# A change to a kernel

A Trainium2 kernel in raw Bass. Each change is traced through the code before it is run; then its result is given, and at the end why.

## The inputs

From the reference program:

~~~python
kernel_name = 'mk_adj_preln_d2_adj_r2_1492f6'
_drawn_inputs = setup_inputs
def setup_inputs(seed: int=0):
    np.random.seed(seed)
    _w = jnp.asarray
    def _rec_inputs():
        import jax
        import jax.numpy as jnp
        _gk = jax.random.key(seed)
        x = -0.0005207 + 1.001 * jax.random.normal(jax.random.fold_in(_gk, 1), (8192, 128), jnp.float32)
        _a = jax.random.bernoulli(jax.random.fold_in(_gk, 2), 0.000244141, (8192, 8192))
        _a = jnp.logical_or(_a, jnp.swapaxes(_a, -1, -2))
        _a = jnp.logical_or(_a, jnp.eye(8192, dtype=bool))
        _af = _a.astype(jnp.float32)
        adj = _af
        return (x, adj)
    x, adj = _rec_inputs()
    def _L0_gnn_setup():
        import jax, jax.numpy as jnp
        import numpy as np
        NEG_INF = -9000000000000000.0
        ALPHA = 0.2
        key = jax.random.key(seed)
        ks = jax.random.split(key, 8)
        N, F = (4096, 128)
        h = jax.random.normal(ks[0], (N, F), dtype=jnp.float32)
        adj = jax.random.randint(ks[1], (N, N), 0, 2).astype(jnp.float32)
        W = jax.random.normal(ks[2], (F, F), dtype=jnp.float32) * 0.05
        a = jax.random.normal(ks[3], (2 * F, 1), dtype=jnp.float32) * 0.05
        w_ih = jax.random.normal(ks[4], (3 * F, F), dtype=jnp.float32) * 0.05
        w_hh = jax.random.normal(ks[5], (3 * F, F), dtype=jnp.float32) * 0.05
        b_ih = jax.random.normal(ks[6], (3 * F,), dtype=jnp.float32) * 0.05
        b_hh = jax.random.normal(ks[7], (3 * F,), dtype=jnp.float32) * 0.05
        return {'h': h, 'adj': adj, 'W': W, 'a': a, 'w_ih': w_ih, 'w_hh': w_hh, 'b_ih': b_ih, 'b_hh': b_hh}
    _L0_gnn_all = _L0_gnn_setup()
    _L0_gnn_in = {k: v for k, v in _L0_gnn_all.items() if k in ('W', 'a', 'w_ih', 'w_hh', 'b_ih', 'b_hh')}
    del _L0_gnn_all
    def _L1_gnn_setup():
        import jax, jax.numpy as jnp
        import numpy as np
        N_NODES = 8192
        D_FEAT = 128
        key = jax.random.key(seed)
        k1, k2, k3 = jax.random.split(key, 3)
        x = jax.random.normal(k1, (N_NODES, D_FEAT), dtype=jnp.float32)
        adj_matrix = jax.random.uniform(k2, (N_NODES, N_NODES), dtype=jnp.float32) / N_NODES
        W = jax.random.normal(k3, (D_FEAT, D_FEAT), dtype=jnp.float32) / np.sqrt(D_FEAT)
        b = jnp.zeros((D_FEAT,), dtype=jnp.float32)
        return {'x': x, 'adj_matrix': adj_matrix, 'W': W, 'b': b}
    _L1_gnn_all = _L1_gnn_setup()
    _L1_gnn_in = {k: v for k, v in _L1_gnn_all.items() if k in ('W', 'b')}
    del _L1_gnn_all
    return {'x': x, 'adj': adj, 'L0_gnn_W': _L0_gnn_in['W'], 'L0_gnn_a': _L0_gnn_in['a'], 'L0_gnn_w_ih': _L0_gnn_in['w_ih'], 'L0_gnn_w_hh': _L0_gnn_in['w_hh'], 'L0_gnn_b_ih': _L0_gnn_in['b_ih'], 'L0_gnn_b_hh': _L0_gnn_in['b_hh'], 'L1_gnn_W': _L1_gnn_in['W'], 'L1_gnn_b': _L1_gnn_in['b']}
def setup_inputs(seed=0):
    import zlib
    import numpy as np
    out = dict(_drawn_inputs(seed))
    spreads = {'L1_gnn_b': (0.0, 0.1)}
    factors = {'L0_gnn_a': 8.0, 'L0_gnn_b_hh': 4.693}
    for name, (base, spread) in spreads.items():
        noise = np.random.default_rng([zlib.crc32(name.encode()), seed]).standard_normal(out[name].shape)
        drawn = base * np.exp(spread * noise) if base else spread * noise
        out[name] = jnp.asarray(drawn.astype(out[name].dtype))
    for name, factor in factors.items():
        out[name] = (out[name] * factor).astype(out[name].dtype)
    return out
~~~

## The kernel

This version passes the check below. Parts that the changes do not touch are left out, as marked.

~~~python
from contextlib import ExitStack
import concourse.bass as bass
from concourse import mybir
N = 8192
F = 128
P = 128
NT = N // P
CH = 2048
NC = N // CH
GC = 512
NG = N // GC
GPC = CH // GC
# ... lines 13 to 16 left out
SLOPE = 0.2
# ... lines 18 to 22 left out
EPS = 1e-5
RW = 256
NS = N // RW
JC = 16
CS = NT // JC
TW = F + 1
TC = 2 * TW + 2
TSCALE = 2048.0
MARK = 0.5
SPREAD = 12.0
WNORM = 2.0
WSCALE = 64.0
# ... lines 35 to 41 stand in the diff
LATE = CS + 25
BY_DVE = 6
# ... lines 44 to 51 left out
AX = mybir.AxisListType
# ... lines 53 to 55 left out
        def sem(name):
            return outer.enter_context(nc.semaphore(name))
# ... lines 58 to 62 left out
def binary_adjacency(nc, sem, redo, xb, adjb, w, wt, a, wiht, whht, b_ih, b_hh, w1t, b1, out):
    ctx = ExitStack()
    with ctx:
        def sb(name, shape, dt=f32):
            return ctx.enter_context(nc.sbuf_tensor(name, shape, dt))
# ... lines 68 to 70 left out
        WG = sb("WG", [P, NT, F + 3])
        X = [sb(f"X{b}", [P, JC * RW]) for b in range(2)]
        M = sb("M", [P, 2 * CS, JC * RW // 4], u32)
        Y = [sb(f"Y{b}", [P, JC * RW // 4], u32) for b in range(2)]
        AE = sb("AE", [P, 4, TC])
        JK = sb("JK", [P, 8 * TW])
        R = sb("R", [P, 8, RW])
        X1, XT, HS, HT = [[R[:, i, :], R[:, j, :]] for i, j in ((0, 1), (5, 2), (6, 3), (7, 4))]
# ... lines 79 to 85 left out
        h2n = sb("h2n", [P, RW])
        h2T = sb("h2T", [P, RW])
# ... lines 88 to 108 stand in the diff
        kt = sb("kt", [P, 4])
        nz = sb("nz", [P, NS // 2, 2 * CS + 2])
# ... lines 111 to 118 stand in the diff
        hTq += [Y[1][:, k * 512:(k + 1) * 512].bitcast(f32) for k in range(2)]
        GS = WG[:, :, :].rearrange("p t f -> p (t f)")[:, 0:NT * F].bitcast(f16).rearrange("p (t f) -> p t f", f=2 * F)
        PB = [AEf[:, 0:8 * TW].rearrange("p (j f) -> p j f", f=TW),
              JK[:, :].rearrange("p (j f) -> p j f", f=TW)]
        YW = [X[0][:, :].bitcast(u32), X[1][:, :].bitcast(u32)]
# ... lines 124 to 126 left out
        junk = JK[:, 0:JC * RW // 4].bitcast(u8)
# ... lines 128 to 130 left out
        Z = [Mf[:, b * JC * RW:(b + 1) * JC * RW] for b in range(2)]
        stx = JK[:, 0:NT * 6].rearrange("p (t k) -> p t k", k=6)
        mvx = JK[:, 400:400 + NT * 2].rearrange("p (t k) -> p t k", k=2)
# ... lines 134 to 139 stand in the diff
        dmb = rzf[:, 0:P]
        wraw = R[:, 1:4, :].rearrange("p r f -> p (r f)")
# ... lines 142 to 148 left out
        sq0 = kt[:, 2:4]
# ... lines 150 to 156 left out
        y_d = nc.dram_tensor("mask_bytes", [NS, P, CS, JC * RW // 4], u32).ap()
        b_d = nc.dram_tensor("bias_parts", [3, 5, F], bf16).ap()
        x1_d = nc.dram_tensor("x_after_gat", [P, NT, F], f32).ap()
        ACC = ps("ACC", 4 * 512)
        bank = [ACC[:, b * 512:(b + 1) * 512] for b in range(4)]
        A = [[bank[2 * m + t] for m in range(2)] for t in range(2)]
        A3 = [ACC[:, m * 1024:(m + 1) * 1024].rearrange("p (t f) -> p t f", f=512) for m in range(2)]
        TG = ps("TG")
        GP = ps("GP", 1024)
        GQ = ps("GQ")
        TGh = TG[:, 0:RW].bitcast(f16).rearrange("p (k f) -> p k f", f=RW)
        GP3 = GP[:, :].rearrange("p (t f) -> p t f", f=512)
        GQ3 = GQ[:, 0:RW].rearrange("p (t f) -> p t f", f=F)
        WB = bank
        TP = [TG, GQ]
        PH2 = bank
        w_in, b_in, wt_in = sem("w_in"), sem("b_in"), sem("wt_in")
        p_x = [sem(f"p_x{q}") for q in range(8)]
        p_id, p_one, p_bias, p_wa, p_ab = sem("p_id"), sem("p_one"), sem("p_bias"), sem("p_wa"), sem("p_ab")
# ... lines 176 to 180 left out
        p_dm, p_dmt, p_k, p_sq, p_exp = (sem(n) for n in ("p_dm", "p_dmt", "p_k", "p_sq", "p_exp"))
        p_nd = sem("p_nd")
        t_p, t_hi, t_lo = sem("t_p"), sem("t_hi"), sem("t_lo")
# ... lines 184 to 189 stand in the diff
        c_st = [sem(f"c_st{b}") for b in range(2)]
        c_y, c_cnt, c_ua, c_ud, c_m1, c_m2, c_pe = (
# ... lines 192 to 197 left out
        g_a, g_1, g_b, g_2, d_rh, d_tmp, g_3 = (sem(n) for n in ("g_a", "g_1", "g_b", "g_2", "d_rh", "d_tmp", "g_3"))
        d_u, d_x1, d_st, d_mv, d_ve, g_rs, d_h2 = (
            sem(n) for n in ("d_u", "d_x1", "d_st", "d_mv", "d_ve", "g_rs", "d_h2"))
# ... lines 201 to 206 left out
        k_v, k_all, k_say, k_df = sem("k_v"), sem("k_all"), sem("k_say"), sem("k_df")
        def wait(eng, s, value):
            if not isinstance(value, int) or value > 0:
                eng.wait_ge(s, value)
        def each_row_block(eng, slot, last=0):
# ... lines 212 to 215 left out
                    slot(k * 2 + u, u, k)
            for g in range(NS - 2 * last, NS):
# ... lines 218 to 225 stand in the diff
            return M[:, CS + c, :]
        def rows(words, jj):
            return words.bitcast(f8)[:, jj * RW:(jj + 1) * RW]
        with nc.Block() as block:
            @block.sync
            def _(sp):
# ... lines 232 to 234 left out
                for dst, src in ((brow[0:1, :], b_ih[2 * F:3 * F].rearrange("(r c) -> r c", c=F)),
# ... lines 236 to 239 left out
                    sp.dma_start(dst, src).then_inc(b_in, 16)
                sp.wait_ge(p_x[7], 16)
                for k in range(16):
# ... lines 243 to 247 left out
                    if k in (7, 15):
                        b = k // 15
                        sp.dma_start(X[b][:, :], adjb[b, :, :]).then_inc(c_in[b], 16)
                    if k == 9:
                        sp.wait_ge(p_bias, 8)
                        for part in range(3):
                            sp.dma_start(b_d[part, :, :], bpart[part]).then_inc(b_in, 16)
                sp.wait_ge(p_sq, 3)
                sp.dma_start(s_d, srow).then_inc(p_sout, 16)
# ... lines 257 to 265 stand in the diff
                    sp.wait_ge(p_htout[b], 64)
                s_all = s_d.rearrange("t p -> (t p)").rearrange("(o n) -> o n", o=1)
                def s_load(g, u):
                    sp.dma_start(SB[u][:, :], s_all[:, bass.ts(g, RW)].to_broadcast([P, RW])).then_inc(s_in[u], 16)
                def x1_store(q, u):
                    sp.wait_ge(d_x1, q + 1)
                    sp.dma_start(x1_d[:, bass.ts(q, 2), :], X1[u].rearrange("p (t f) -> p t f", f=F)).then_inc(
                        x_out[u], 16)
                def rows_load(q, u):
                    wait(sp, d_x1, q - 1)
# ... lines 276 to 280 left out
                def slot(g, u, k):
                    for c in range(CS):
                        b = c % 2
                        if in_range(g, 0):
                            sp.wait_ge(c_y, g * CS + c + 1)
                            sp.dma_start(y_d[g, :, c, :], Y[b][:, :]).then_inc(c_st[b], 16)
                            if not (isinstance(g, int) and g == NS - 1 and c > 1):
                                if not (isinstance(g, int) and g == 0):
                                    sp.wait_ge(c_cnt, (g - 1) * CS + c + 1)
                                sp.dma_start(X[b][:, :], adjb[g * CS + c + 2, :, :]).then_inc(c_in[b], 16)
                        if c == 3 and in_range(g, 2):
                            x1_store(g - 2, u)
                        if c == 3 and in_range(g, 0):
                            rows_load(g, u)
                        if c == 1 and in_range(g, 0) and not (isinstance(g, int) and g == NS - 1):
# ... lines 296 to 333 left out
                    sp.wait_ge(q_out[u], NS // 2 * 16)
            @block.gpsimd
# ... lines 336 to 343 stand in the diff
                nc.gpsimd.memset(bhid, 0.0).then_inc(p_bias, 1)
                pool.wait_ge(p_id, 1)
# ... lines 346 to 349 left out
                def deviation(q):
                    pool.wait_ge(p_sd, q + 1)
                    at = slice(q * 8, q * 8 + 8)
                    nc.gpsimd.tensor_tensor(rsx[:, at], sdx[:, at], half[:, 0:1].to_broadcast([P, 8]), ALU.pow).then_inc(
# ... lines 354 to 359 stand in the diff
                nc.gpsimd.tensor_scalar(brow[0:4, :], brow[0:4, :], WSCALE, None, ALU.mult).then_inc(p_bias, 1)
                src = [brow] + bres
# ... lines 362 to 372 left out
                nc.gpsimd.tensor_copy(GW[:, 0, :, :], wrawv).then_inc(p_bias, 1)
                pool.wait_ge(p_bias, 10)
                nc.gpsimd.tensor_tensor(GW[:, 1, :, :], wrawv, GW[:, 0, :, :], ALU.subtract).then_inc(p_bias, 1)
                pool.wait_ge(p_id, 2)
                nc.gpsimd.tensor_copy(identh[:, :], ident[:, :]).then_inc(p_bias, 1)
                def slot(g, u, k):
# ... lines 379 to 388 stand in the diff
            @block.scalar
            def _(act):
# ... lines 391 to 398 left out
                def column(k):
                    act.wait_ge(p_tr, k + 1)
                    wait(act, p_htout[k % 4], k // 4 * 16)
                    nc.scalar.activation(hTq[k % 4], TP[k % 2][:, :], ACT.Relu).then_inc(p_ht, 1)
                def features(k):
                    act.wait_ge(p_wh, k + 1)
                    nc.scalar.activation(
                        WG[:, k * 4:k * 4 + 4, 0:F + 2].rearrange("p (b t) f -> p b t f", t=2),
# ... lines 407 to 413 stand in the diff
                        ins = nc.scalar.activation(H[:, t, :], H[:, t, :], ACT.Identity, bias=nmx[:, t:t + 1],
                                                   scale=rsx[:, t:t + 1])
# ... lines 416 to 421 left out
                features(15)
                act.wait_ge(p_sb, 1)
# ... lines 424 to 434 stand in the diff
                        act.wait_ge(b_in, 128)
                    j, m = i // 2 * 8, i % 2
                    nc.scalar.activation(TB[:, j:j + 8, m, 0:TW], PB[i % 2], ACT.Copy).then_inc(t_hi, 1)
                def sign_mask(g, u, k, c):
                    if c == 0:
                        if isinstance(g, int) and g == 0:
                            act.wait_ge(p_nd, 2)
                            act.wait_ge(p_hout, 128)
                        else:
# ... lines 444 to 450 stand in the diff
                        j = c * JC + jj
                        ins = nc.scalar.activation(rows(mask1(c), jj), SB[u][:, :], ACT.Sigmoid, scale=STEEP,
                                                   bias=dsteep[:, j:j + 1], saturate=False)
                    ins.then_inc(c_ua, 1)
                def count(g, u, k, c):
                    act.wait_ge(c_in[c % 2], (k * 4 + u * 2 + c // 2 + 1) * 16)
                    if isinstance(g, int) and g == 1 and c == 0:
                        act.wait_ge(t_lo, 16)
                    wait(act, c_cnt, (g - 1) * CS + c)
                    at = u * CS + c
                    nc.scalar.activation(junk[:, 0:SEEN], X[c % 2][:, 0:SEEN].bitcast(u32), ACT.Sign,
                                         accum_out=nz[:, bass.ds(k, 1), at:at + 1].rearrange("p k c -> p (k c)")).then_inc(
                                             c_cnt, 1)
                def evacuate(q, m):
# ... lines 465 to 468 left out
                    wait(act, d_hp, q)
                    nc.scalar.activation(AE[:, 2 * m:2 * m + 2, 0:2 * TW], A3[m][:, :, 0:2 * TW], ACT.Copy).then_inc(
                        e_ev[m], 1)
                def gate_sigmoids(q):
                    act.wait_ge(g_b, q + 1)
                    wait(act, d_x1, q)
                    nc.scalar.activation(rz[:, :, :], GP3[:, :, F:3 * F], ACT.Sigmoid,
                                         scale=1.0 / WSCALE).then_inc(g_2, 1)
# ... lines 477 to 482 stand in the diff
                def normed_columns(q):
                    act.wait_ge(g_c, q + 1)
                    nc.scalar.activation(h2T[:, :], TG[:, RW:2 * RW], ACT.Relu).then_inc(g_4, 1)
                def projected_high(q):
                    act.wait_ge(g_d, q + 1)
                    nc.scalar.activation(GS[:, bass.ts(q, 2), 0:F], GQ3, ACT.Copy, scale=GSCALE).then_inc(g_5, 1)
                def slot(g, u, k):
                    main = in_range(g, 0)
                    first = isinstance(g, int) and g == 0
                    final = isinstance(g, int) and g == NS - 1
                    for c in range(CS):
                        if main:
                            if first:
                                for i in range(4 * c, 4 * c + 2):
                                    table_high(i)
# ... lines 498 to 503 stand in the diff
                            if in_range(g, 2):
                                gate_sigmoids(g - 2)
                        if c == 2:
                            if in_range(g, 1):
                                evacuate(g - 1, 1)
                            if in_range(g, 3):
# ... lines 510 to 515 stand in the diff
                                    count(g, u, k, c + 1)
                            elif c == CS - 1 and not final:
                                count(g + 1, 1 - u, k + u, 0)
                        if c == 1 and in_range(g, 1):
# ... lines 520 to 524 left out
                def ones_sum(t):
                    act.wait_ge(q_half, 16 + t + 1)
                    wait(act, q_sum, 16 + t)
                    nc.scalar.activation(junk8, halves[t % 2], ACT.Copy, accum_out=cy[:, t:t + 1]).then_inc(q_sum, 1)
                def late_load(n):
                    if n < CS:
                        act.dma_start(Z[n % 2], adjb[n, :, :]).then_inc(c_in[n % 2], 16)
                    else:
                        first = CS + (n - CS) * GROUP
                        last = min(first + GROUP, NS * CS)
                        act.dma_start(Z[n % 2][:, 0:(last - first) * (JC * RW - SEEN)].rearrange(
                            "p (c k) -> p c k", k=JC * RW - SEEN),
                            adjb[first:last, :, SEEN:JC * RW].rearrange("c p k -> p c k")).then_inc(c_in[n % 2], 16)
                def late_count(n):
                    act.wait_ge(c_in[n % 2], (NS * 2 + n // 2 + 1) * 16)
                    act.wait_ge(c_cnt, COUNTED + n)
                    k, at = (0, n) if n < CS else ((n - CS) % 16, 2 * CS + (n - CS) // 16)
                    parts = min(GROUP, NS * CS - CS - (n - CS) * GROUP)
                    cols = JC * RW if n < CS else parts * (JC * RW - SEEN)
                    nc.scalar.activation(junk[:, 0:cols], Z[n % 2][:, 0:cols].bitcast(u32), ACT.Sign,
                                         accum_out=nz[:, k:k + 1, at:at + 1].rearrange("p k c -> p (k c)")).then_inc(
# ... lines 546 to 556 left out
            def _(dve):
# ... lines 558 to 570 left out
                def normalised(q):
                    dve.wait_ge(p_rs, q + 1)
                    at = slice(q * 8, q * 8 + 8)
# ... lines 574 to 599 left out
                def ones_of(g, u, k, c):
                    dve.wait_ge(c_in[c % 2], (k * 4 + u * 2 + c // 2 + 1) * 16)
                    wait(dve, c_st[c % 2], (k * 4 + u * 2 + c // 2) * 16)
                    wait(dve, c_m2, g * CS + c - 1)
                    if isinstance(g, int) and g == 0 and c == 1:
# ... lines 605 to 607 left out
                    nc.vector.tensor_scalar(Y[c % 2][:, :].bitcast(f8), X[c % 2][:, :], 1.0, MARK, ALU.is_equal, ALU.mult,
# ... lines 609 to 612 left out
                dcol = WG[:, :, 1:2].rearrange("p t f -> p (t f)")
                nc.vector.tensor_reduce(bad[:, 6:7], dcol, AX.X, ALU.max).then_inc(p_dm, 1)
                nc.vector.tensor_scalar(sq, scol, GRAIN, GRAIN, ALU.add, ALU.subtract).then_inc(p_sq, 1)
                dve.wait_ge(p_dm, 1)
                nc.vector.tensor_scalar(dmb, ones[:, :], bad[:, 6:7], None, ALU.mult).then_inc(p_dm, 1)
                nc.vector.tensor_reduce(bad[:, 5:6], dcol, AX.X, ALU.min)
                nc.vector.tensor_scalar(nd[:, :], dcol, -1.0, None, ALU.mult)
                nc.vector.tensor_scalar(dq, dcol, GRAIN, GRAIN, ALU.add, ALU.subtract).then_inc(p_nd, 1)
# ... lines 621 to 623 left out
                nc.vector.tensor_reduce(kt[:, 2:3], GP[:, 0:P], AX.X, ALU.max).then_inc(p_k, 1)
                dve.wait_ge(p_k, 1)
                nc.vector.tensor_scalar(kt[:, 0:1], kt[:, 2:3], -1.0, None, ALU.mult)
                nc.vector.tensor_scalar(kt[:, 1:2], kt[:, 2:3], -SLOPE, None, ALU.mult).then_inc(p_k, 1)
                nc.vector.tensor_scalar(sk, scol, kt[:, 2:3], 0.0, ALU.add, ALU.max).then_inc(p_sq, 1)
                nc.vector.tensor_copy(srow, GP[0:NT, P:2 * P]).then_inc(p_sq, 1)
                def table_product(i):
# ... lines 631 to 637 stand in the diff
                        dve.wait_ge(t_sc, 2)
                    wait(dve, t_lo, i - 1)
                    j, m = i // 2 * 8, i % 2
                    by = (bt, dt_)[m][:, j:j + 8].rearrange("p (j o) -> p j o", o=1).to_broadcast([P, 8, TW])
                    nc.vector.tensor_tensor(PB[i % 2], WG[:, j:j + 8, 2:F + 3], by, ALU.mult).then_inc(t_p, 1)
# ... lines 643 to 647 left out
                def compare(g, u, k, c):
                    if c == 0:
# ... lines 650 to 656 stand in the diff
                    ins.then_inc(c_ud, 1)
                def combine(g, c):
                    wait(dve, c_ud, (g - 1) * CS + c + 1)
# ... lines 660 to 662 left out
                    if isinstance(g, int) and g == 0 and c == 0:
# ... lines 664 to 666 left out
                def gate_step(qh, u, n, q):
                    halving, gating = qh is not None, q is not None
                    if halving:
                        dve.wait_ge(g_in[u], (n + 1) * 48)
                        wait(dve, g_b, qh)
                        dve.sem_inc(turn, 1)
                        nc.vector.tensor_copy(HH[:, 0, :], HT[u]).then_inc(d_hh, 1)
                    if gating:
                        dve.wait_ge(g_2, q + 1)
                        wait(dve, g_3, q)
                        nc.vector.tensor_tensor(tmp[:, :, :], rz[:, :, 0:F], GP3[:, :, 3 * F:4 * F], ALU.mult).then_inc(
# ... lines 678 to 681 left out
                    if gating:
                        dve.wait_ge(d_rh, q + 1)
                        nc.vector.tensor_tensor(tmp[:, :, :], tmp[:, :, :], GP3[:, :, 0:F], ALU.add).then_inc(d_tmp, 1)
# ... lines 685 to 800 left out
                def finish(t, u, b, n):
# ... lines 802 to 805 left out
                    wait(dve, q_o, t)
                    dve.wait_ge(q_x[u], (n + 1) * 16)
                    nc.vector.scalar_tensor_tensor(low, sums[:, :, F:2 * F], 1.0 / (GSCALE * MARK),
                                                   XT[u].rearrange("p (t f) -> p t f", f=F), ALU.mult,
                                                   ALU.add).then_inc(q_lo, 1)
                    dve.wait_ge(q_lo, t + 1)
                    wait(dve, q_out[u], n * 16)
                    nc.vector.scalar_tensor_tensor(to, sums[:, :, 0:F], 1.0 / (GSCALE * MARK), low, ALU.mult,
                                                   ALU.add).then_inc(q_o, 1)
                def examine():
                    gh = GS[:, :, 0:F]
                    nc.vector.tensor_reduce(bad[:, 0:1], gh, AX.XY, ALU.max).then_inc(k_v, 1)
                    nc.vector.tensor_reduce(bad[:, 1:2], gh, AX.XY, ALU.min).then_inc(k_v, 1)
                    nc.vector.tensor_reduce(bad[:, 2:3], rden[:, :], AX.X, ALU.max).then_inc(k_v, 1)
                    nc.vector.tensor_tensor(bad[:, 5:6], kt[:, 2:3], bad[:, 5:6], ALU.subtract).then_inc(k_v, 1)
                    nc.vector.tensor_tensor(tmp[:, 0, :], wext[:, 2:F + 2], wext[:, 2:F + 2], ALU.mult).then_inc(k_df, 1)
                    dve.wait_ge(k_v, 4)
                    nc.vector.scalar_tensor_tensor(bad[:, 0:1], bad[:, 1:2], -1.0, bad[:, 0:1], ALU.mult,
                                                   ALU.max).then_inc(k_v, 1)
                    dve.wait_ge(d_x1, NS)
                    nc.vector.tensor_tensor(AEf[:, 0:6 * F].rearrange("p (k f) -> p k f", f=3 * F), GW[:, 0, :, :],
                                            GW[:, 0, :, :], ALU.mult).then_inc(k_v, 1)
                    dve.wait_ge(k_v, 6)
                    nc.vector.tensor_reduce(bad[:, 1:2], AEf[:, 0:6 * F], AX.X, ALU.max).then_inc(k_v, 1)
                def tally():
                    dve.wait_ge(c_cnt, COUNTED + LATE)
                    dve.wait_ge(q_sum, 16 + NS)
                    nc.vector.tensor_reduce(odd[:, :, 0:1], nz[:, :, :], AX.X, ALU.add).then_inc(k_df, 1)
                    nc.vector.tensor_reduce(odd[:, :, 1:2], cy[:, :].rearrange("p (k u) -> p k u", u=2), AX.X,
                                            ALU.add).then_inc(k_df, 1)
                    dve.wait_ge(k_df, 3)
                    nc.vector.scalar_tensor_tensor(odd[:, :, 0:1], odd[:, :, 1:2], -1.0 / MARK, odd[:, :, 0:1], ALU.mult,
                                                   ALU.add).then_inc(k_df, 1)
                def judge():
                    dve.wait_ge(k_w, 3)
                    nc.vector.tensor_reduce(bad[:, 3:4], GP[:, 0:NS // 2], AX.X, ALU.max).then_inc(k_v, 1)
                    nc.vector.tensor_reduce(bad[:, 4:5], GP[:, P:2 * P], AX.X, ALU.max).then_inc(k_v, 1)
                    nc.vector.tensor_scalar(bad[:, 7:8], bad[:, 0:1], GMOST * GSCALE, None, ALU.is_le).then_inc(k_v, 1)
                    limits = ((0, GLEAST * GSCALE, ALU.is_ge), (1, WMOST, ALU.is_le), (2, 2.0 ** 10, ALU.is_le), (3, 0.5, ALU.is_le),
                              (4, WNORM, ALU.is_le), (5, SPREAD, ALU.is_le))
                    for n, (at, limit, op) in enumerate(limits):
                        dve.wait_ge(k_v, 10 + n)
                        nc.vector.scalar_tensor_tensor(bad[:, 7:8], bad[:, at:at + 1], limit, bad[:, 7:8], op,
                                                       ALU.mult).then_inc(k_v, 1)
                    dve.wait_ge(k_v, 16)
                    nc.vector.tensor_scalar(bad[:, 7:8], bad[:, 7:8], 0.5, None, ALU.is_lt).then_inc(k_v, 1)
# ... lines 852 to 872 left out
            def _(pe):
                pe.wait_ge(w_in, 64)
                nc.tensor.matmul(GP[:, 0:2], wtt, acol, start=True, stop=True).then_inc(p_wa, 1)
                def weighted(k):
                    pe.wait_ge(p_ht, k + 1)
                    wait(pe, p_ev, k - 1)
                    for b in range(2):
                        for d in range(2):
                            at = d * (F + 2)
# ... lines 882 to 899 left out
                nc.tensor.matmul(GP[:, 512:512 + RW], ones[:, :], diag, start=True, stop=True).then_inc(p_sb, 1)
                pe.wait_ge(p_sq, 1)
                nc.tensor.transpose(GP[0:NT, P:2 * P], sq, ident[:, :]).then_inc(p_dmt, 1)
                pe.wait_ge(p_dm, 2)
                nc.tensor.transpose(GP[:, 0:P], dmb, ident[:, :]).then_inc(p_dmt, 1)
                def products(g, c, m):
                    for t in range(2):
                        for jj in range(JC):
                            ins = nc.tensor.matmul(A[t][m][:, 0:2 * TW],
                                                   rows((mask1, mask2)[m](c), jj)[:, t * P:(t + 1) * P],
                                                   TB[:, c * JC + jj, m, 0:2 * TW], start=(c == 0 and jj == 0),
                                                   stop=(c == CS - 1 and jj == JC - 1))
                    return ins
                def attended(q):
                    wait(pe, g_4, q - 1)
                    pe.wait_ge(d_hp, q + 1)
                    if isinstance(q, int) and q == 0:
                        pe.wait_ge(p_bias, 12)
                    for part in range(2):
                        for t in range(2):
                            ins = nc.tensor.transpose(TGh[:, part, t * F:(t + 1) * F], hpp[:, part, t * F:(t + 1) * F],
                                                      identh[:, :])
                    ins.then_inc(g_a, 1)
# ... lines 923 to 941 stand in the diff
                    for t in range(2):
# ... lines 943 to 945 left out
                def projected(q):
                    pe.wait_ge(g_4, q + 1)
# ... lines 948 to 959 stand in the diff
                        if in_range(g, 1):
                            pe.wait_ge(g_1, g)
                        if in_range(g, 2):
                            normed(g - 2)
                        if in_range(g, 1):
                            gates(g - 1, 1 - u, k if u else k - 1)
                    if c == 3 and in_range(g, 2):
                        projected(g - 2)
                def slot(g, u, k):
                    for c in range(CS):
                        if isinstance(g, int) and g == 0:
                            pe.wait_ge(t_lo, 4 * (c + 1))
                        for m in range(2):
                            pe.wait_ge((c_m1, c_m2)[m], g * CS + c + 1)
                            if c == 0:
                                wait(pe, e_ev[m], g)
# ... lines 976 to 983 left out
                def span(t, b, d, first, last):
                    for j in range(first, last):
                        ins = nc.tensor.matmul(PH2[b][:, d * 2 * F:(d + 1) * 2 * F],
                                               YB[b][:, j * RW + d * P:j * RW + (d + 1) * P], GS[:, j, :],
                                               start=(d == 0 and j == 0), stop=(d == 1 and j == NT - 1),
                                               skip_group_check=True)
# ... lines 990 to 1010 left out
                for b in range(3):
                    for d in range(2):
                        ins = span(b, b, d, early, NT)
                    ins.then_inc(q_pe, 1)
                def sums():
                    pe.wait_ge(k_df, 4)
                    nc.tensor.matmul(GP[:, 0:NS // 2], ones[:, :], odd[:, :, 0:1].rearrange("p g o -> p (g o)"), start=True,
                                     stop=True)
                    nc.tensor.matmul(GP[:, P:2 * P], ones[:, :], tmp[:, 0, :], start=True, stop=True).then_inc(k_w, 1)
                def rest(t, b, n):
                    pe.wait_ge(q_in[b], (n + 1) * 16)
                    wait(pe, q_o, t - 3)
                    pe.sem_inc(turn, 1)
                    for d in range(2):
                        ins = span(t, b, d, 0, NT)
                        if d == 0 and isinstance(t, int) and t == NS - 1:
# ... lines 1027 to 1034 left out
                pe.wait_ge(k_v, 17)
                nc.tensor.matmul(TG[0:1, 0:1], bad[:, 7:8], ones[:, 0:1], start=True, stop=True).then_inc(k_all, 1)
def any_adjacency(nc, outer, xb, adj, w, a, w_ih, w_hh, b_ih, b_hh, w1, b1, out):
# ... lines 1038 to 1041 left out
    with ctx:
        def sb(name, shape, dt=f32):
            return ctx.enter_context(nc.sbuf_tensor("any_" + name, shape, dt))
        def ps(name):
            return ctx.enter_context(nc.psum_tensor("any_" + name, [P, 512], f32))
        def sem(name):
            return outer.enter_context(nc.semaphore("any_" + name))
# ... lines 1049 to 1054 left out
        ones = sb("ones", [1, P])
# ... lines 1056 to 1065 left out
        bias = sb("bias", [P, 4 * F])
        b1b = sb("b1b", [P, F])
        epst = sb("epst", [P, 1])
        stat = sb("stat", [P, 6])
        mv = sb("mv", [P, 2])
        rstd = sb("rstd", [P, 1])
# ... lines 1072 to 1081 left out
        ve = sb("ve", [P, 1])
        step_v, step_p = sb("step_v", [P, 2 * NC]), sb("step_p", [P, 2 * NC])
        half = sb("half", [P, 1])
# ... lines 1085 to 1094 left out
        TP = [ps(f"TP{b}") for b in range(NB)]
        TG = ps("TG")
        GP = ps("GP")
        OP = ps("OP")
        OQ = ps("OQ")
        ACC = [OP, OQ]
        s_in, s_id, s_tr, s_cp, s_v = (sem(n) for n in ("w_in", "w_id", "w_tr", "w_cp", "w_v"))
        with nc.Block() as block:
# ... lines 1103 to 1126 left out
            def _(pe):
                pe.wait_ge(s_in, 160)
                pe.wait_ge(s_id, 5)
                for k in range(8):
                    src = raw[:, k, :] if k < 7 else w1T[:, :]
                    bank = (TP[0], TP[1])[k // 4]
# ... lines 1133 to 1167 left out
        with nc.Block() as block:
# ... lines 1169 to 1197 left out
            def _(act):
                act.sem_inc(n_hT, CREDIT)
                with act.Fori(0, NT // B) as k:
                    act.wait_ge(n_dve, CREDIT + k * 6 + 4)
                    nc.scalar.activation(sdb, mvb[:, :, 1:2].rearrange("p b k -> p (b k)"), ACT.Sqrt,
                                         bias=epst[:, :]).then_inc(n_std, 1)
# ... lines 1204 to 1209 left out
            def _(pe):
# ... lines 1211 to 1214 left out
                with pe.Fori(0, NT // B) as k:
# ... lines 1216 to 1223 left out
                    for b in range(B):
                        at = (b % 2) * (F + 2)
# ... lines 1226 to 1243 left out
        def wait(eng, s, value):
            if not isinstance(value, int) or value > 0:
                eng.wait_ge(s, value)
# ... lines 1247 to 1254 left out
        with nc.Block() as block:
# ... lines 1256 to 1403 left out
            def _(act):
                def add(e, u, c):
# ... lines 1406 to 1434 left out
                PLAN = {0: ["f2"], 1: ["late"], 2: ["f3"], 4: ["g0", "x0"], 5: ["x1"], 7: ["x2"], 8: ["g1"], 10: ["m", "x3"],
# ... lines 1436 to 1460 left out
            def _(pe):
# ... lines 1462 to 1496 left out
                PLAN = {0: (2, 2), 2: (2, 3), 4: (1, 0), 6: (1, 1)}
                def slot(T, u, n):
                    has_t = not (isinstance(T, int) and T > NT - 1)
                    for c in range(NG):
# ... lines 1501 to 1504 left out
                        if c in PLAN:
                            back, part = PLAN[c]
# ... lines 1507 to 1609 left out
~~~

## The check

Each version is built for the chip and then run in the instruction-level simulator with its race detector on. The run must end, and the outputs must be finite and agree with the reference within bounds. A version can fail by a data race, a semaphore race, a deadlock, NaN or inf, wrong values, a read of memory that it has not written, or a refusal by the build. The simulator fills memory that was never written with NaN and refuses most reads of bytes that still belong to an earlier tile.

## Change 1, to the kernel above

~~~diff
--- before.py
+++ after.py
@@ -35,7 +35,7 @@
 WMOST = 2.0 ** 28
 STEEP = 2.0 ** 60
 GRAIN = 2.0 ** -16
-ON_ACT = 10
+ON_ACT = (9, 10, 10, 10)
 SEEN = JC * RW * 13 // 16
 GROUP = 5
 COUNTED = (NS - 1) * CS
@@ -88,21 +88,16 @@
         GW = sb("GW", [P, 2, 2, 3 * F], f16)
         HH = sb("HH", [P, 2, RW], f16)
         w1T = sb("w1T", [P, F])
-        BI = sb("BI", [P, 5 * F], bf16)
+        BI = sb("BI", [P, F], bf16)
         onesb = sb("onesb", [P, P], bf16)
         ident = sb("ident", [P, P])
         identh = sb("identh", [P, P], f16)
         ones = sb("ones", [P, P])
         wext = sb("wext", [P, F + 2])
-        epst = sb("epst", [P, 1])
-        half = sb("half", [P, 2])
         rden = sb("rden", [P, NT])
         st = sb("st", [P, 2, 6])
         mv = sb("mv", [P, 2, 2])
-        ve = sb("ve", [P, 2])
-        rstd = sb("rstd", [P, 2])
-        bt = sb("bt", [P, NT])
-        dt_ = sb("dt", [P, NT])
+        BB = sb("BB", [P, 4 * F])
         ct = sb("ct", [P, NT])
         nd = sb("nd", [P, NT])
         dsteep = sb("dsteep", [P, NT])
@@ -111,8 +106,9 @@
         cy = sb("cy", [P, NS])
         odd = sb("odd", [P, NS // 2, 2])
         bad = sb("bad", [P, 8])
-        wsq = sb("wsq", [P, 1])
         verdict = sb("verdict", [1, 1])
+        few = sb("few", [P, 8])
+        epst, wsq, half, ve, rstd = few[:, 0:1], few[:, 1:2], few[:, 2:4], few[:, 4:6], few[:, 6:8]
         H = M[:, :, :].rearrange("p c k -> p (c k)").bitcast(f32).rearrange("p (t f) -> p t f", f=F)
         AEf = AE[:, :, :].rearrange("p t f -> p (t f)")
         hTq = [AEf[:, k * 512:(k + 1) * 512] for k in range(2)]
@@ -134,6 +130,8 @@
         sdx = JK[:, 530:530 + NT]
         rsx = JK[:, 600:600 + NT]
         nmx = JK[:, 670:670 + NT]
+        BG = X1[0].bitcast(bf16)
+        bt, dt_ = BB[:, 0:NT], BB[:, NT:2 * NT]
         wtt = X1[0][:, 0:F]
         acol = X1[0][:, F:F + 2]
         rzf = rz[:, :, :].rearrange("p t f -> p (t f)")
@@ -184,6 +182,9 @@
         t_sc = k_w = sem("t_sc")
         d_hi = t_lo
         d_hh, d_hl = sem("d_hh"), sem("d_hl")
+        g_sum = p_wa
+        g_bb = p_ab
+        g_pre = sem("g_pre")
         q_half = t_p
         q_sum = t_hi
         c_in = [sem(f"c_in{b}") for b in range(2)]
@@ -218,8 +219,8 @@
                 slot(g, g % 2, g // 2)
         def in_range(g, back):
             return not isinstance(g, int) or 0 <= g - back < NS
-        def first_on_act(g):
-            return 0 if isinstance(g, int) and g == 0 else JC - ON_ACT
+        def first_on_act(g, c):
+            return 0 if isinstance(g, int) and g == 0 else JC - ON_ACT[c]
         def mask1(c):
             return M[:, c, :]
         def mask2(c):
@@ -257,9 +258,10 @@
                 sp.wait_ge(b_in, 128)
                 sp.wait_ge(p_one, 1)
                 for part in range(3):
-                    sp.dma_start(BI[32 * part:32 * part + 1, :],
-                                 b_d[part, :, :].rearrange("r c -> (r c)").rearrange("(o n) -> o n", o=1)).then_inc(
+                    sp.dma_start(BG[32 * part:32 * part + 1, :],
+                                 b_d[part, 0:4, :].rearrange("r c -> (r c)").rearrange("(o n) -> o n", o=1)).then_inc(
                                      b_in, 16)
+                    sp.dma_start(BI[32 * part:32 * part + 1, :], b_d[part, 4:5, :]).then_inc(b_in, 16)
                 sp.wait_ge(p_sout, 16)
                 sp.wait_ge(p_hout, 128)
                 for b in range(4):
@@ -336,8 +338,8 @@
             def _(pool):
                 nc.gpsimd.memset(ident[:, :], 0.0).then_inc(p_id, 1)
                 nc.gpsimd.memset(ones[:, :], 1.0)
-                nc.gpsimd.memset(epst[:, :], EPS)
-                nc.gpsimd.memset(half[:, :], -0.5)
+                nc.gpsimd.memset(epst, EPS)
+                nc.gpsimd.memset(half, -0.5)
                 nc.gpsimd.memset(onesb[:, :], 1.0)
                 nc.gpsimd.memset(nz[:, LATE - CS - 16:16, 2 * CS + 1:2 * CS + 2], 0.0)
                 nc.gpsimd.memset(BI[:, :], 0.0).then_inc(p_one, 1)
@@ -354,6 +356,8 @@
                         p_rs, 1)
                 for q in range(4):
                     deviation(q)
+                pool.wait_ge(p_wa, 1)
+                nc.gpsimd.memset(X1[0], 0.0)
                 pool.wait_ge(b_in, 80)
                 nc.gpsimd.tensor_tensor(brow, brow, bhid, ALU.add).then_inc(p_bias, 1)
                 pool.wait_ge(p_bias, 2)
@@ -379,10 +383,10 @@
                     if in_range(g, 2):
                         q = g - 2
                         pool.wait_ge(d_mv, q + 1)
-                        nc.gpsimd.tensor_tensor(ve[:, :], mv[:, :, 1:2].rearrange("p t k -> p (t k)"),
+                        nc.gpsimd.tensor_tensor(ve, mv[:, :, 1:2].rearrange("p t k -> p (t k)"),
                                                 epst[:, 0:1].to_broadcast([P, 2]), ALU.add).then_inc(d_ve, 1)
                         pool.wait_ge(d_ve, q + 1)
-                        nc.gpsimd.tensor_tensor(rstd[:, :], ve[:, :], half[:, :], ALU.pow).then_inc(g_rs, 1)
+                        nc.gpsimd.tensor_tensor(rstd, ve, half, ALU.pow).then_inc(g_rs, 1)
                 each_row_block(pool, slot)
                 for g in range(NS, NS + 2):
                     slot(g, g % 2, g // 2)
@@ -407,7 +411,7 @@
                         A3[k % 2][:, :, 0:2 * (F + 2)].rearrange("p b (t f) -> p b t f", f=F + 2),
                         ACT.Copy).then_inc(p_ev, 1)
                 act.wait_ge(p_one, 1)
-                nc.scalar.activation(wsq[:, :], epst[:, :], ACT.Exp)
+                nc.scalar.activation(wsq, epst, ACT.Exp)
                 for q in range(8):
                     act.wait_ge(p_nm, q + 1)
                     for t in range(q * 8 + BY_DVE, q * 8 + 8):
@@ -424,11 +428,11 @@
                 nc.scalar.activation(SB[0][:, :], GP[:, 512:512 + RW], ACT.Copy).then_inc(p_sbe, 1)
                 act.wait_ge(p_k, 2)
                 dcol = WG[:, :, 1:2].rearrange("p t f -> p (t f)")
-                nc.scalar.activation(bt[:, :], dcol, ACT.Exp, bias=kt[:, 0:1]).then_inc(p_exp, 1)
-                nc.scalar.activation(dt_[:, :], dcol, ACT.Exp, bias=kt[:, 1:2], scale=SLOPE).then_inc(p_exp, 1)
+                nc.scalar.activation(bt, dcol, ACT.Exp, bias=kt[:, 0:1]).then_inc(p_exp, 1)
+                nc.scalar.activation(dt_, dcol, ACT.Exp, bias=kt[:, 1:2], scale=SLOPE).then_inc(p_exp, 1)
                 act.wait_ge(p_sq, 2)
                 nc.scalar.activation(ct[:, :], sk, ACT.Exp, scale=SLOPE - 1.0).then_inc(p_exp, 1)
-                nc.scalar.activation(wsq[:, :], epst[:, :], ACT.Sigmoid)
+                nc.scalar.activation(wsq, epst, ACT.Sigmoid)
                 def table_high(i):
                     act.wait_ge(t_p, i + 1)
                     if i == 0:
@@ -444,7 +448,7 @@
                             act.wait_ge(s_in[u], (k + u) * 16)
                     wait(act, c_pe, (g - 1) * CS + c + 1)
                     act.sem_inc(turn, 1)
-                    for jj in range(first_on_act(g), JC):
+                    for jj in range(first_on_act(g, c), JC):
                         if isinstance(g, int) and g == 0 and jj == JC // 2 - 2:
                             for i in range(4 * c + 2, 4 * c + 4):
                                 table_high(i)
@@ -477,6 +481,12 @@
                 def candidate(q):
                     act.wait_ge(d_tmp, q + 1)
                     nc.scalar.activation(nn[:, :, :], tmp[:, :, :], ACT.Tanh, scale=1.0 / WSCALE).then_inc(g_3, 1)
+                def gate_bias(q):
+                    wait(act, d_tmp, q)
+                    if isinstance(q, int) and q == 0:
+                        act.wait_ge(g_bb, 2)
+                    nc.scalar.activation(GP3[:, :, :], BB[:, :].rearrange("p (o f) -> p o f", o=1).to_broadcast(
+                        [P, 2, 4 * F]), ACT.Copy).then_inc(g_pre, 1)
                 def attended_columns(q):
                     act.wait_ge(g_a, q + 1)
                     nc.scalar.activation(hpT[:, :, :], TGh, ACT.Copy).then_inc(g_1, 1)
@@ -498,6 +508,10 @@
                             sign_mask(g, u, k, c)
                         if c == 0 and in_range(g, 2):
                             attended_columns(g - 2)
+                        if c == 1 and isinstance(g, int) and g == 1:
+                            act.wait_ge(g_sum, 2)
+                            act.wait_ge(t_p, 16)
+                            nc.scalar.activation(BB[:, :], GP[:, 0:4 * F], ACT.Copy).then_inc(g_bb, 1)
                         if c == 1:
                             if in_range(g, 3):
                                 normed_columns(g - 3)
@@ -510,6 +524,8 @@
                                 projected_high(g - 3)
                             if in_range(g, 2):
                                 candidate(g - 2)
+                            if in_range(g, 1):
+                                gate_bias(g - 1)
                         if main:
                             if c + 1 < CS:
                                 if not first:
@@ -631,7 +647,7 @@
                     if i == 0:
                         for n, table in enumerate((bt, dt_)):
                             dve.wait_ge(p_exp, n + 1)
-                            nc.vector.tensor_scalar(table[:, :], table[:, :], TSCALE, None, ALU.mult).then_inc(t_sc, 1)
+                            nc.vector.tensor_scalar(table, table, TSCALE, None, ALU.mult).then_inc(t_sc, 1)
                         dve.wait_ge(p_one, 2)
                         for b in range(2):
                             dve.wait_ge(p_htout[b], 64)
@@ -650,7 +666,7 @@
                         dve.wait_ge(s_in[u], (k + u) * 16)
                     wait(dve, c_pe, (g - 1) * CS + c + 1)
                     dve.sem_inc(turn, 1)
-                    for jj in range(first_on_act(g)):
+                    for jj in range(first_on_act(g, c)):
                         j = c * JC + jj
                         ins = nc.vector.tensor_scalar(rows(mask1(c), jj), SB[u][:, :], nd[:, j:j + 1], None, ALU.is_ge,
                                                       saturate=False)
@@ -923,19 +939,17 @@
                 def gates(q, u, n):
                     pe.wait_ge(g_1, q + 1)
                     pe.wait_ge(d_hl, q + 1)
-                    wait(pe, d_tmp, q)
-                    if isinstance(q, int) and q == 0:
-                        pe.wait_ge(b_in, 176)
+                    pe.wait_ge(g_pre, q + 1)
                     for t in range(2):
                         bank = GP[:, t * 512:(t + 1) * 512]
                         a_t, a_l = [hpT[:, part, t * F:(t + 1) * F] for part in range(2)]
                         h_t, h_l = [HH[:, part, t * F:(t + 1) * F] for part in range(2)]
-                        nc.tensor.matmul(bank, onesb[:, :], BI[:, 0:4 * F], start=True, stop=False)
                         for left, part in ((a_t, 0), (a_t, 1), (a_l, 0)):
-                            nc.tensor.matmul(bank[:, 0:3 * F], left, GW[:, part, 0, :], start=False, stop=False)
+                            nc.tensor.matmul(bank[:, 0:3 * F], left, GW[:, part, 0, :], start=False, stop=False,
+                                             skip_group_check=True)
                         for left, part in ((h_t, 0), (h_t, 1), (h_l, 0)):
                             ins = nc.tensor.matmul(bank[:, F:4 * F], left, GW[:, part, 1, :], start=False,
-                                                   stop=(left is h_l))
+                                                   stop=(left is h_l), skip_group_check=True)
                     ins.then_inc(g_b, 1)
                 def normed(q):
                     pe.wait_ge(d_h2, q + 1)
@@ -948,12 +962,16 @@
                     wait(pe, d_lo, q)
                     for t in range(2):
                         at = GQ[:, t * F:(t + 1) * F]
-                        nc.tensor.matmul(at, onesb[:, :], BI[:, 4 * F:5 * F], start=(t == 0), stop=False,
+                        nc.tensor.matmul(at, onesb[:, :], BI[:, :], start=(t == 0), stop=False,
                                          skip_group_check=True)
                         ins = nc.tensor.matmul(at, h2T[:, t * F:(t + 1) * F], w1T[:, :], start=False, stop=(t == 1),
                                                skip_group_check=True)
                     ins.then_inc(g_d, 1)
                 def after(g, u, k, c):
+                    if c == 0 and isinstance(g, int) and g == 1:
+                        pe.wait_ge(b_in, 224)
+                        nc.tensor.matmul(GP[:, 0:4 * F], onesb[:, :], BG, start=True, stop=True).then_inc(
+                            g_sum, 1)
                     if c == 1 and in_range(g, 1):
                         attended(g - 1)
                     if c == 2:
~~~

### Trace

1. The diff in order:
   - `ON_ACT` becomes a tuple, one entry per chunk.
   - `BI` shrinks to `[P, F]`. `bt` and `dt_` become views of the new `BB` `[P, 4F]`, and five small tiles become views of `few`.
   - `BG` is a bf16 view of `X1[0]`.
   - `g_sum = p_wa`, `g_bb = p_ab` and the new `g_pre` appear.
   - `first_on_act` takes `c`.
   - SP loads six bias pieces instead of three.
   - Pool clears `X1[0]` after `p_wa`.
   - ACT gains `gate_bias` (writes both `GP` banks) and a one-time copy `GP` to `BB` at g=1, c=1.
   - PE `gates` loses its bias matmul and its `d_tmp` and `b_in` waits, and gains `g_pre`. All its matmuls now have `start=False`.
   - `projected` reads the whole of `BI`.
   - PE `after` gains a bias sum at g=1, c=0.

2. Mask split. With c=0, `first_on_act` gives 16-9=7, so DVE does rows 0..6 and ACT 7..15. With c=1..3 it gives 6 and 10. Both users pass the same `(g, c)`, and g=0 returns 0 for both. Every row is written once.

3. Small tiles. `few` is 8 wide: `epst` 0, `wsq` 1, `half` 2:4, `ve` 4:6, `rstd` 6:8. The slices are disjoint. The changed `epst`, `half`, `ve` and `rstd` uses keep their shapes; `epst[:, 0:1]` still indexes a `[P, 1]` view.

4. Bias loads. `BG` has 256 fp32 words, so 512 bf16, and `b_d[part, 0:4, :]` gives 4*128=512. `BI` gets 128. Six DMAs add 96 to 128, which is 224, exactly what PE waits for. SP waits for 128 before issuing them, so ACT's earlier wait for 128 cannot be met by these. Does the Pool clear of `X1[0]` precede the loads? It stands ahead of the `p_bias` operations, and SP waits `p_bias` 8 before it writes `b_d`. Each Pool core runs its share in order, so a later completion covers the memset. The clear waits `p_wa` 1, the matmul that reads `wtt` and `acol`. Partitions other than 0, 32 and 64 therefore hold zeros.

5. `BB` lifetime. `bt` and `dt_` occupy columns 0:128 of `BB` and are last read by `table_product(15)`, which increments `t_p` to 16. The copy into `BB` waits `t_p` 16. No overlap remains.

6. `GP` between blocks. `gate_bias(q)` waits `d_tmp` q, whose producer is the last DVE reader of block q-1's gates (`GP3[:, :, 0:F]`). The sigmoid read precedes that through `g_2`. PE then waits `g_pre` q+1. The removed `d_tmp` wait is covered this way, and the removed `b_in` wait by the one in `after`.

7. Written bits. The Trainium skill's PSUM page says ACT writes leave the bits alone, and that a matmul without the start flag adds only where the bit is set. Bank 0: the sum over `GP[:, 0:4 * F]` with `start=True` sets all 512 columns. Bank 1: the last printed matmul there before the gates is `GP[:, 512:512 + RW]` with `start=True`. It clears the whole bank and sets columns 0..255 only. In `gates(0)`, t=1, columns 256:384 meet clear bits at the first matmul, and 384:512 at the first `h_t` matmul. Both overwrite the preset bias. Rows 128..255 of block 0 would lose the update-gate bias and the hidden candidate bias. From block 1 on, those bits are set. This would be a finite error in 128 rows, if the run gets that far.

8. Does it get that far? The new ACT wait is `act.wait_ge(g_sum, 2)` at g=1, c=1. `p_wa` had 1 from the opening matmul, and the second increment is PE's bias sum in `after(1, u, k, 0)`.

9. What must PE finish before `after(1, ..., 0)`? PE's slot for c=0 begins, with m=0, with `pe.wait_ge(c_m1, 5)` and then `wait(pe, e_ev[m], g)`, so `e_ev[0]` must reach 1. For m=1, `e_ev[1]` must reach 1. The call of `after` is among lines left out, but everything ahead of those lines in the chunk body is printed and contains no call. The earliest place left in that body is behind the `e_ev[0]` wait, and the natural place is behind both.

10. Who raises `e_ev`? Only `evacuate(q, m)` on ACT. For m=1 the call is printed: `if c == 2: if in_range(g, 1): evacuate(g - 1, 1)`, so `e_ev[1]` reaches 1 in ACT's slot g=1 at c=2. For m=0 the printed slot body has no call up to `if c == 1 and in_range(g, 1):`, the last statement of the c iteration, whose body is left out. Any call in it comes behind the new copy.

11. ACT by hand, g=1. At c=0: `sign_mask` (waits `c_pe` 1), then the count. At c=1: `sign_mask` (`c_pe` 2), then the new wait `g_sum` 2. ACT's stream stops there until PE issues the sum, with both `evacuate(0, 0)` and `evacuate(0, 1)` still ahead in ACT's stream.

12. PE by hand. Block 0 ends with `c_pe` at 4. In block 1, c=0, `c_m1` can reach 5, then PE waits `e_ev[0]` 1. Nothing ahead of ACT's stop supplies it. Even if m=0 passed, m=1 needs `e_ev[1]` 1 from ACT at c=2, past the same stop. PE waits for ACT and ACT waits for PE.

13. Could an earlier arrangement break the cycle? Before the change, ACT's waits on PE in this phase concern work of earlier blocks, among them `attended_columns(g - 2)`, `gate_sigmoids(g - 2)`, `normed_columns(g - 3)`. PE, for its part, runs behind ACT, since `gates(g - 1)` at c=2 needs `g_1` from ACT's next slot. The new wait is the only one that asks PE for the current block at c=1. An unseen call of `after` for g=1 out of turn would be the only escape, and no printed line suggests one.

14. Two faults stand. The lost bias in bank 1 comes only at `gates(0)`. The cycle between `g_sum` and `e_ev` comes earlier, in block 1 chunk 0, on every schedule. The forecast is a hang.

Verdict before the run: it deadlocks (chance of passing: 4 in 100).

### Result

The version deadlocked.

~~~text
DeadlockException: Deadlock detected!
simulate(): machine quiescent with 9 timeline(s) still parked — deadlock:
  Core 0: ACT waits for PE, PE waits for ACT.
  The program has branches, so an instruction said to be still to come may never run.
  Core 0: ACT is stuck at I-920 (EventSemaphore, just before kernel.py:514): p_wa (Sem114) is 1 and must be >= 2. PE I-4051 (Matmult, kernel.py:973) would add 1, but comes 66 instructions after I-3982, where PE is stuck.
  Core 0: PE is stuck at I-3982 (EventSemaphore, just before kernel.py:924): e_ev0 (Sem166) is 0 and must be >= 1. ACT I-926 (Activation, kernel.py:474) would add 1, but comes 4 instructions after I-920, where ACT is stuck; 7 more instructions would add to it.
  Core 0: SP is stuck at I-159 (DMACopy, kernel.py:292): c_cnt (Sem154) is 2 and must be >= 3. ACT I-924 (Activation, kernel.py:465) would add 1, but comes 3 instructions after I-920, where ACT is stuck; 54 more instructions would add to it.
  Core 0: DVE is stuck at I-2263 (EventSemaphore, just before kernel.py:678): c_ua (Sem155) is 6 and must be >= 7. ACT I-938 (Activation, kernel.py:456) would add 1, but comes 15 instructions after I-920, where ACT is stuck; 25 more instructions would add to it.
  Core 0: PL is stuck at I-632 (TensorTensor, kernel.py:386): d_mv (Sem182) is 0 and must be >= 1. DVE I-2405 (BNStatsAggregate, kernel.py:758) would add 1, bu
~~~

## Trying a fix

Steps 11 and 12 found it: ACT I-920 holds `p_wa`, alias `g_sum`, at 1, and PE I-3982 holds `e_ev0` at 0. The copy must follow both evacuations, so `gate_bias(0)` takes it. Step 7's clear bits in bank 1 need a second sum.

~~~diff
--- before.py
+++ after.py
@@ -485,4 +485,7 @@
                     wait(act, d_tmp, q)
                     if isinstance(q, int) and q == 0:
+                        act.wait_ge(g_sum, 2)
+                        act.wait_ge(t_p, 16)
+                        nc.scalar.activation(BB[:, :], GP[:, 0:4 * F], ACT.Copy).then_inc(g_bb, 1)
                         act.wait_ge(g_bb, 2)
                     nc.scalar.activation(GP3[:, :, :], BB[:, :].rearrange("p (o f) -> p o f", o=1).to_broadcast(
@@ -509,8 +512,4 @@
                         if c == 0 and in_range(g, 2):
                             attended_columns(g - 2)
-                        if c == 1 and isinstance(g, int) and g == 1:
-                            act.wait_ge(g_sum, 2)
-                            act.wait_ge(t_p, 16)
-                            nc.scalar.activation(BB[:, :], GP[:, 0:4 * F], ACT.Copy).then_inc(g_bb, 1)
                         if c == 1:
                             if in_range(g, 3):
@@ -971,6 +970,8 @@
                     if c == 0 and isinstance(g, int) and g == 1:
                         pe.wait_ge(b_in, 224)
-                        nc.tensor.matmul(GP[:, 0:4 * F], onesb[:, :], BG, start=True, stop=True).then_inc(
-                            g_sum, 1)
+                        for t in range(2):
+                            ins = nc.tensor.matmul(GP[:, t * 512:(t + 1) * 512], onesb[:, :], BG, start=True,
+                                                   stop=True)
+                        ins.then_inc(g_sum, 1)
                     if c == 1 and in_range(g, 1):
                         attended(g - 1)
~~~

ACT now passes `evacuate(0, 0)` and `evacuate(0, 1)` before it waits for `g_sum`, so PE can finish block 1, chunk 0 and issue the sums; DVE, already at `c_ua` 7, has supplied that chunk's masks. The two started matmuls set every bit in both banks, and `g_sum` still rises once. The risk left is in unprinted uses of `p_ab` or `X1[0]`, which the first run never reached; a pass is likely. Chance of passing: 83 in 100.

The patched version passed the check.

The pass confirms that the cycle is gone; it was not run on a chip. That the second sum keeps the biases in bank 1 rests on step 7 and the printed lines. "The copy must follow both evacuations" is too strong: issuing the sum ahead of PE's first block-1 `e_ev` wait would also cut the cycle. In the message `c_ua` is 6 and DVE waits for 7; that DVE "has supplied that chunk's masks" leaned on left-out lines. The first run had passed the opening, so only uses of `p_ab` and `X1[0]` behind its stop were unreached. The cure gives up the copy's earlier place and adds one matmul to PE's stream.

## Why change 1 failed

The deciding rule is from the code and the message: each engine runs its stream in program order, so a wait cannot stand ahead of what its producer needs from the same stream. Before the change, `gates` started each bank with its own bias matmul, and ACT's stream held no `g_sum` wait. A chip would hang too: the waits are the kernel's own, and the Trainium skill's page on debugging hangs names unsatisfiable semaphore waits as a cause.

The trace in hindsight. Steps 9 to 12 decided it, and the message confirms the pair. Step 4 misplaces the Pool clear: `nc.gpsimd.memset(bhid, 0.0).then_inc(p_bias, 1)` stands ahead of it, so the clear precedes only the later `p_bias` operations. SP's wait for 8 needs those later ones, so the step's conclusion holds.

Steps 9 and 10 rested on left-out lines for the call of `after` and of `evacuate(.., 0)`. The message settles both: the sum lies behind PE's stop, and the increment of `e_ev0` behind ACT's.

Step 7's second fault, clear bits in columns 256..511 of bank 1 at `gates(0)`, was never reached by the failing run. The patched version closes it on the printed lines, since its second started matmul covers that whole bank. By the Trainium skill's PSUM page the pattern without the second sum would overwrite those biases on a chip; that is not run.

To carry over. When a handoff is added between two engines, place the wait and its increment each in its engine's stream and check that the producer does not first need, directly or through another engine, something the waiting engine issues later, here `g_sum` against `e_ev`.
